# A change to a kernel

A Trainium2 kernel in raw Bass. Each change is traced through the code before it is run; then its result is given, and at the end why.

## The inputs

From the reference program:

~~~python
kernel_name = 'mk_gnn_resnorm_d4_gnn_r8_b9b66f'
~~~

The reference program's inputs, by name, type and shape:

~~~text
x: float32 [6250, 64]
src: int32 [200000]
dst: int32 [200000]
edge_attr_16: float32 [200000, 16]
edge_attr_64: float32 [200000, 64]
L0_gnn_We1: float32 [64, 64]
L0_gnn_be1: float32 [64]
L0_gnn_Wm1: float32 [64, 64]
L0_gnn_bm1: float32 [64]
L0_gnn_eps1: float32 [1]
L0_gnn_gamma1: float32 [64]
L0_gnn_beta1: float32 [64]
L0_gnn_We2: float32 [64, 64]
L0_gnn_be2: float32 [64]
L0_gnn_Wm2: float32 [64, 64]
L0_gnn_bm2: float32 [64]
L0_gnn_eps2: float32 [1]
L0_gnn_gamma2: float32 [64]
L0_gnn_beta2: float32 [64]
L1_gnn_w_i: float32 [64]
L1_gnn_w_j: float32 [64]
L3_gnn_W_e: float32 [16, 64]
L3_gnn_b_e: float32 [64]
L3_gnn_W_gin: float32 [64, 64]
L3_gnn_b_gin: float32 [64]
L3_gnn_gamma: float32 [64]
L3_gnn_beta: float32 [64]
~~~

## The kernel

This version passes the check below. Parts that the changes do not touch are left out, as marked.

~~~python
import concourse.bass as bass
from concourse import mybir
from contextlib import ExitStack
f32 = mybir.dt.float32
bf16 = mybir.dt.bfloat16
i32 = mybir.dt.int32
ALU = mybir.AluOpType
ACT = mybir.ActivationFunctionType
AX = mybir.AxisListType.X
P = 128
N = 6250
E = 200000
D = 64
D3 = 16
NT = -(-N // P)
NP = NT * P
LAST = N - (NT - 1) * P
C = 8
GE = C * P
RING = 4
G = -(-E // GE)
G += -G % RING
ROUNDS = G // RING
EP = G * GE
Q = G // 2
EPS = 1e-5
SLOPE = 0.01
ALPHA_TOTAL = 1.0 + 1.0 / 2.0 + 1.0 / 3.0
BANK = 512
def need(eng, sem, value):
# ... lines 31 to 42 stand in the diff
    def __init__(self, eng, sem):
        self.eng, self.sem, self.count = eng, sem, 0
    def then(self, instruction):
        instruction.then_inc(self.sem, 1)
        self.count += 1
        self.eng.wait_ge(self.sem, self.count)
def build_program(nc, x, src, dst, edge16, edge64, We2, be2, Wm2, bm2, eps2, gamma2, beta2,
                  w_i, w_j, W_e, b_e, W_gin, b_gin, gamma3, beta3, out):
    with ExitStack() as ctx:
        def sb(name, shape, dt=f32, where=ctx):
            return where.enter_context(nc.sbuf_tensor(name, shape, dt))
        def sem(name, where=ctx):
            return where.enter_context(nc.semaphore(name))
        bank = [ctx.enter_context(nc.psum_tensor(f"bank{j}", [P, BANK], f32)) for j in range(6)]
        wide = ctx.enter_context(nc.psum_tensor("wide", [P, 2 * BANK], f32))
        table = [x] + [nc.dram_tensor(f"table{n}", (NP, D), f32, kind="Internal").ap() for n in (1, 2, 3)]
        si_row = nc.dram_tensor("si_row", (NP,), f32, kind="Internal").ap()
        ident = sb("ident", [P, P])
        ones = sb("ones", [P, P])
        iota0 = sb("iota0", [P, P])
        iota = sb("iota", [P, P])
        real = sb("real", [P, 1])
        dst_rel = sb("dst_rel", [P, G * C])
        src_lo = sb("src_lo", [P, G * C])
# ... lines 67 to 73 stand in the diff
        out_deg = sb("out_deg", [P, NT])
        rows = sb("rows", [P, 2, NT, D])
        stat = sb("stat", [P, 8, NT])
        WeBD = sb("WeBD", [P, P])
        WmBD = sb("WmBD", [P, P])
        W3BD = sb("W3BD", [P, C * D])
        Wgin = sb("Wgin", [D, D])
        be_col = sb("be_col", [P, 1])
        bm_row = sb("bm_row", [1, C * D])
        eps_col = sb("eps_col", [P, 1])
        vec = {n: sb(n + "_b", [P, D]) for n in ("gamma2", "beta2", "w_i", "w_j", "b_e", "b_gin", "gamma3", "beta3")}
        with ExitStack() as ps:
            dst_i = sb("dst_i", [Q, 2 * GE], i32, ps)
            src_i = sb("src_i", [Q, 2 * GE], i32, ps)
            lo_i = sb("lo_i", [Q, 2 * GE], i32, ps)
            byrow = [sb(f"byrow{j}", [Q, 2 * GE], f32, ps) for j in range(3)]
            iota_i = sb("iota_i", [P, P + 1], i32, ps)
# ... lines 91 to 95 left out
            span_i = sb("span_i", [1, 1], i32, ps)
            s_idx, s_zero, s_w, s_iota, s_v = (sem(n, ps) for n in ("s_idx", "s_zero", "s_w", "s_iota", "s_v"))
            s_const, s_rows, s_turned, s_kept, s_ends, s_row1, s_diag, s_base = (
                sem(n, ps) for n in ("s_const", "s_rows", "s_turned", "s_kept", "s_ends", "s_row1", "s_diag", "s_base"))
            with nc.Block() as block:
                @block.sync
                def _(sp):
# ... lines 103 to 116 left out
                    for h in range(2):
                        at = slice(h * D, (h + 1) * D)
                        sp.dma_start(WeBD[at, at], We2).then_inc(s_w, 16)
                        sp.dma_start(WmBD[at, at], Wm2).then_inc(s_w, 16)
# ... lines 121 to 132 left out
                def _(dve):
# ... lines 134 to 138 left out
                    nc.vector.tensor_scalar(ident[:, :], iota0[:, :], part[:, 0:1], None, ALU.is_equal).then_inc(s_const, 1)
# ... lines 140 to 145 left out
                    two = byrow[0][:, :].rearrange("q (b e) -> q b e", b=2)
                    nc.vector.tensor_reduce(low[:, :], two, AX, ALU.min)
                    chain.then(nc.vector.tensor_reduce(high[:, :], two, AX, ALU.max))
                    chain.then(nc.vector.tensor_tensor(high[:, :], high[:, :], low[:, :], ALU.subtract))
                    for b in range(2):
                        last = nc.vector.tensor_scalar(diag[:, b, :], ident[0:Q, 0:Q], low[:, b:b + 1], None, ALU.mult)
# ... lines 152 to 160 left out
                    for j, kept in enumerate((dst_rel, src_lo, src_hi)):
# ... lines 162 to 175 left out
                def _(pe):
# ... lines 177 to 180 left out
                    for b in range(2):
                        nc.tensor.matmul(bank[4][0:1, b * P:b * P + Q], low[:, b:b + 1], ident[0:Q, 0:Q], start=True, stop=True)
                    for b in range(2):
                        last = nc.tensor.matmul(bank[4][0:1, (2 + b) * P:(2 + b) * P + Q], high[:, b:b + 1], ident[0:Q, 0:Q], start=True, stop=True)
# ... lines 185 to 188 left out
                    for j in range(3):
                        for b in range(2):
                            from_ = byrow[j][:, b * GE:(b + 1) * GE].rearrange("q (p c) -> q c p", c=C)
                            for h in range(2):
                                n = (j * 2 + b) * 2 + h
                                need(pe, s_kept, n - 1)
                                for c in range(4):
                                    last = nc.tensor.transpose(bank[n % 2][:, c * P:c * P + Q], from_[:, 4 * h + c, :], ident[0:Q, 0:Q])
                                last.then_inc(s_turned, 1)
        npasses = nc.values_load(passes[0:1, 0:1], min_val=1, max_val=NT)
        S = {n: sem(n) for n in (
            "attr_in", "idx_in", "gathered",
            "x_turned", "a_turned", "a_kept", "e_product", "e_done", "summed", "m_done", "m_product", "msg_done",
            "hot_done", "scattered", "added",
            "hist_done", "moved", "may_gather",
            "v_a", "v_b", "scaled", "keys_done", "masked", "keys_turned", "hot_turned", "hot_kept", "max_found",
# ... lines 205 to 218 stand in the diff
                def _(dve):
# ... lines 220 to 226 stand in the diff
                    for s in S.values():
                        sp.sem_clear(s)
                    for name in ("attr_in", "idx_in"):
                        for s in ring_sems[name]:
                            sp.sem_clear(s)
                @block.gpsimd
                def _(pool):
                    for s in ring_sems["gathered"]:
                        pool.wait_ge(s, 16 * C * ROUNDS)
# ... lines 236 to 238 left out
        def edge_loads(xg, idx, attr, attr_dram, width):
            idx_view = src.rearrange("(i r p c) -> i r p c", r=RING, p=P, c=C)
            attr_view = None if attr is None else attr_dram.rearrange("(i r p c) d -> i r p (c d)", r=RING, p=P, c=C)
            def program(sp, attr_used):
                def step(i, r):
# ... lines 244 to 248 left out
                over_groups(sp, step)
            return program
        def gathers(layer, xg, idx):
            def program(pool, rows_used):
                def step(i, r):
# ... lines 254 to 256 left out
                    for c in range(C):
                        nc.gpsimd.indirect_dma_start(xg[:, r, c, 0:D], None, table[layer][:, :],
                                                     bass.IndirectOffsetOnAxis(ap=idx[:, r, c:c + 1], axis=0),
                                                     ).then_inc(ring_sems["gathered"][r], 16)
                over_groups(pool, step)
            return program
        def one_hot(hot, i, r, ring=2):
            n = RING * i + r
# ... lines 265 to 273 stand in the diff
            attr = sb("attr", [P, RING, C * D], f32, ls)
            attrT = sb("attrT", [P, 4 * P], f32, ls)
            eaT = sb("eaT", [P, 4 * P], f32, ls)
            sumT = sb("sumT", [P, 4 * P], f32, ls)
            mT = sb("mT", [P, 2, 4 * P], f32, ls)
            msg = sb("msg", [P, 2, C, D], f32, ls)
            hot = sb("hot", [P, 2, C, P], f32, ls)
            lo_hot = sb("lo_hot", [P, 2, C, P], bf16, ls)
            hi_hot = sb("hi_hot", [P, 2, C, NT], bf16, ls)
            pA, pE, pM, pG = bank[0], bank[1], bank[2], bank[3]
# ... lines 284 to 286 left out
            with nc.Fori(0, npasses):
                with nc.Block() as block:
                    load = edge_loads(xg, idx, attr, edge64, C * D)
                    gather = gathers(0, xg, idx)
                    @block.sync
                    def _(sp):
                        load(sp, S["a_turned"])
# ... lines 294 to 297 left out
                    def _(pe):
# ... lines 299 to 306 left out
                        def scatter(n, b):
                            pe.wait_ge(S["msg_done"], n + 1)
                            pe.wait_ge(S["hot_done"], n + 1)
                            need(pe, S["added"], n)
                            for c in range(C):
                                last = nc.tensor.matmul(pG[0:D, 0:P], msg[:, b, c, :], hot[:, b, c, :], start=(c == 0), stop=(c == C - 1))
                            last.then_inc(S["scattered"], 1)
                        def step(i, r):
                            n, b = RING * i + r, r % 2
                            first = isinstance(n, int) and n == 0
                            pe.wait_ge(ring_sems["attr_in"][r], 16 * (i + 1))
                            need(pe, S["a_kept"], n)
                            for j in range(4):
                                last = nc.tensor.transpose(pA[:, j * P:(j + 1) * P], attr[:, r, j * P:(j + 1) * P], ident[:, :])
# ... lines 321 to 323 left out
                            for j in range(4):
                                last = nc.tensor.transpose(pX[b][:, j * P:(j + 1) * P],
                                                           xg[:, r, 2 * j:2 * j + 2, :].rearrange("p c d -> p (c d)"), ident[:, :])
# ... lines 327 to 339 left out
                        def tail():
                            message(G - 1, 1)
                            scatter(G - 1, 1)
                        over_groups(pe, step, tail)
                    @block.scalar
                    def _(act):
                        def messages(n, b):
                            act.wait_ge(S["m_product"], n + 1)
                            need(act, S["scattered"], n - 1)
                            nc.scalar.activation(msg[:, b].rearrange("p c d -> p (c d)"), pM[:, :], ACT.Silu).then_inc(S["msg_done"], 1)
                        def step(i, r):
                            n, b = RING * i + r, r % 2
                            act.wait_ge(S["a_turned"], n + 1)
                            need(act, S["e_product"], n)
                            nc.scalar.copy(attrT[:, :], pA[:, :]).then_inc(S["a_kept"], 1)
                            if not (isinstance(n, int) and n == 0):
                                messages(n - 1, 1 - b)
                            act.wait_ge(S["e_product"], n + 1)
                            need(act, S["summed"], n)
                            nc.scalar.activation(eaT[:, :], pE[:, :], ACT.Silu, bias=be_col[:, 0:1]).then_inc(S["e_done"], 1)
# ... lines 360 to 371 stand in the diff
                            need(dve, S["scattered"], n - 1)
                            one_hot(hot, i, r).then_inc(S["hot_done"], 1)
                            need(dve, S["hist_done"], n - 1)
                            nc.vector.tensor_tensor(lo_hot[:, b], iota0[:, :].unsqueeze(1).to_broadcast([P, C, P]),
                                                    src_lo[:, cols].unsqueeze(2).to_broadcast([P, C, P]), ALU.is_equal)
# ... lines 377 to 383 stand in the diff
                            nc.vector.tensor_tensor(sumT[:, :], pX[b][:, :], eaT[:, :], ALU.add).then_inc(S["summed"], 1)
# ... lines 385 to 391 stand in the diff
                need(pe, s_used, j - 1)
                for t in range(t0, min(t0 + per, NT)):
                    last = nc.tensor.transpose(bank[j % 2][:, (t - t0) * features:(t - t0 + 1) * features],
                                               node_sum[0:features, t * P:(t + 1) * P], ident[0:features, 0:features])
                last.then_inc(s_turn, 1)
        def read_tiles(dve, features, per, s_turn, s_used, use):
            for j, t0 in enumerate(range(0, NT, per)):
                dve.wait_ge(s_turn, j + 1)
# ... lines 400 to 406 left out
        def layer_norm(dve, chain, y, s_var, s_std, turn):
            mean, var = stat[:, 0, :], stat[:, 1, :]
            chain.then(nc.vector.tensor_reduce(mean, y, AX, ALU.add))
            chain.then(nc.vector.tensor_scalar(mean, mean, 1.0 / D, None, ALU.mult))
            chain.then(nc.vector.tensor_tensor(y, y, over_features(mean), ALU.subtract))
            chain.then(nc.vector.tensor_tensor(rows[:, 1], y, y, ALU.mult))
            chain.then(nc.vector.tensor_reduce(var, rows[:, 1], AX, ALU.add))
            nc.vector.tensor_scalar(var, var, 1.0 / D, EPS, ALU.mult, ALU.add).then_inc(s_var, 1)
            dve.wait_ge(s_std, turn)
            chain.then(nc.vector.reciprocal(var, var))
            chain.then(nc.vector.tensor_tensor(xn[:, :, :], y, over_features(var), ALU.mult))
        with ExitStack() as ls:
            names = ("s_v", "s_turn", "s_used", "s_part", "s_total", "s_var", "s_std", "s_table", "s_si", "s_siT", "s_siK",
                     "s_least", "s_leastT", "s_leastR", "s_leastB", "s_row")
            (s_v, s_turn, s_used, s_part, s_total, s_var, s_std, s_table, s_si, s_siT, s_siK,
             s_least, s_leastT, s_leastR, s_leastB, s_row) = (sem(n, ls) for n in names)
            max_row = sb("max_row", [P, NP + P], f32, ls)
            si_all = sb("si_all", [P, NP + P], f32, ls)
# ... lines 425 to 431 left out
            with nc.Block() as block:
                @block.tensor
                def _(pe):
# ... lines 435 to 438 left out
                    nc.tensor.transpose(bank[3][0:1, 0:P], least[:, :], ident[:, :]).then_inc(s_leastT, 1)
# ... lines 440 to 442 left out
                    nc.tensor.transpose(bank[5][0:NT, 0:P], stat[:, 2, :], ident[:, :]).then_inc(s_siT, 1)
# ... lines 444 to 450 left out
                def _(sp):
# ... lines 452 to 457 left out
                    sp.dma_start(si_all[:, 0:NP], si_row.partition_broadcast(P)).then_inc(s_row, 16)
                    sp.wait_ge(s_row, 48)
                @block.vector
                def _(dve):
                    chain = Chain(dve, s_v)
                    nc.vector.tensor_copy(out_deg[:, :], pH[:, 0:NT])
                    nc.vector.memset(max_row[:, :], 0.0)
                    nc.vector.memset(si_all[:, NP:NP + P], 0.0)
                    chain.then(nc.vector.tensor_scalar(eps1[:, :], eps_col[:, :], 1.0, None, ALU.add))
                    read_tiles(dve, D, 8, s_turn, s_used, lambda a, z, v: nc.vector.scalar_tensor_tensor(
                        out=y[:, a:z, :], in0=xn[:, a:z, :], scalar=eps1[:, 0:1], in1=v, op0=ALU.mult, op1=ALU.add))
                    dve.wait_ge(s_used, -(-NT // 8))
                    chain.then(nc.vector.tensor_scalar(y[:, NT - 1, :], y[:, NT - 1, :], real[:, 0:1], None, ALU.mult))
# ... lines 471 to 473 left out
                    chain.then(nc.vector.tensor_tensor(square, flat, flat, ALU.mult))
                    nc.vector.tensor_reduce(parts[:, 1:2], square, AX, ALU.add).then_inc(s_part, 1)
                    dve.wait_ge(s_total, 1)
                    chain.then(nc.vector.tensor_scalar(tot[:, 0:2], bank[2][:, 0:2], 1.0 / (N * D), None, ALU.mult))
                    chain.then(nc.vector.tensor_tensor(tot[:, 2:3], tot[:, 0:1], tot[:, 0:1], ALU.mult))
# ... lines 479 to 482 left out
                    chain.then(nc.vector.tensor_scalar(flat, flat, tot[:, 0:1], tot[:, 5:6], ALU.subtract, ALU.mult))
                    chain.then(nc.vector.tensor_tensor(y, y, over_tiles(vec["gamma2"][:, :]), ALU.mult))
# ... lines 485 to 489 left out
                    chain.then(nc.vector.tensor_tensor(y, xn[:, :, :], over_tiles(vec["w_j"][:, :]), ALU.mult))
# ... lines 491 to 494 left out
                    chain.then(nc.vector.tensor_tensor(y, xn[:, :, :], over_tiles(vec["w_i"][:, :]), ALU.mult))
# ... lines 496 to 501 left out
            xg = sb("xg1", [P, RING, C, D], f32, ls)
            idx = sb("idx1", [P, RING, C], i32, ls)
            hot = sb("hot1", [P, RING, C, P], f32, ls)
            prod = sb("prod", [P, C, D], f32, ls)
            sj = sb("sj", [P, C], f32, ls)
            key = sb("key", [P, RING, C], f32, ls)
            mask = sb("mask", [P, C, P], f32, ls)
            hotT = sb("hotT", [P, 2, C * P], f32, ls)
# ... lines 510 to 517 stand in the diff
            picked = sb("picked", [P, 2, P], f32, ls)
            cols2 = sb("cols2", [P, 2], f32, ls)
            ea = sb("ea", [P, C], f32, ls)
            eb = sb("eb", [P, C], f32, ls)
            ec = sb("ec", [P, C], f32, ls)
            ex = sb("ex", [P, C], f32, ls)
            msg = sb("msg1", [P, 2, C, D + 1], f32, ls)
            pO = wide
            pK = [bank[0], bank[1]]
            pR, pL, pG = bank[2], bank[3], bank[4]
            zero_state(1)
            with nc.Fori(0, npasses):
                with nc.Block() as block:
                    load = edge_loads(xg, idx, None, None, 0)
                    gather = gathers(1, xg, idx)
                    @block.sync
                    def _(sp):
                        load(sp, None)
# ... lines 536 to 538 left out
                    def reached(n, lag):
                        return not (isinstance(n, int) and n < lag)
                    @block.tensor
                    def _(pe):
# ... lines 543 to 549 left out
                        def turn_keys(n):
                            pe.wait_ge(S["masked"], n + 1)
                            need(pe, S["max_found"], n)
                            for c in range(C):
                                last = nc.tensor.transpose(pK[c // 4][:, (c % 4) * P:(c % 4 + 1) * P], mask[:, c, :], ident[:, :])
                            last.then_inc(S["keys_turned"], 1)
                        def scatter(n, r):
                            pe.wait_ge(S["msg_done"], n + 1)
                            need(pe, S["added"], n)
                            for c in range(C):
                                last = nc.tensor.matmul(pG[0:D + 1, 0:P], msg[:, r % 2, c, :], hot[:, r, c, :], start=(c == 0), stop=(c == C - 1))
                            last.then_inc(S["scattered"], 1)
                        def spread_max(n):
                            pe.wait_ge(S["diag_done"], n + 1)
                            need(pe, S["v_b"], n)
# ... lines 565 to 588 stand in the diff
                    @block.scalar
                    def _(act):
                        def exps(n):
                            act.wait_ge(S["factor_in"], n + 1)
                            need(act, S["scaled"], n)
                            nc.scalar.activation(fac[:, :], drop[:, :], ACT.Exp).then_inc(S["factor_done"], 1)
                            act.wait_ge(S["exp_in"], n + 1)
                            need(act, S["msg_done"], n)
                            nc.scalar.activation(ex[:, :], ec[:, :], ACT.Exp).then_inc(S["exp_done"], 1)
                        def step(i, r):
                            n = RING * i + r
                            if reached(n, 2):
# ... lines 601 to 607 left out
                            act.wait_ge(S["hot_turned"], n + 1)
                            need(act, S["looked_up"], n - 1)
                            for h in range(2):
                                last = nc.scalar.copy(hotT[:, r % 2, h * BANK:(h + 1) * BANK], pO[:, h * BANK:(h + 1) * BANK])
                            last.then_inc(S["hot_kept"], 1)
                        def tail():
                            exps(G - 2)
                            exps(G - 1)
# ... lines 616 to 639 stand in the diff
                            dve.wait_ge(S["v_a"], k + 4)
                            need(dve, S["looked_up"], n)
                            nc.vector.tensor_reduce(cols2[:, :], picked[:, :, :], AX, ALU.add).then_inc(S["cols_done"], 1)
                        def exponents(n, r):
                            k = 6 * n
                            dve.wait_ge(S["looked_up"], n + 1)
                            found = pL[:, 0:2 * C].rearrange("p (c k) -> p c k", k=2)
                            nc.vector.tensor_tensor(ea[:, :], found[:, :, 0], key[:, r, :], ALU.add).then_inc(S["v_a"], 1)
                            dve.wait_ge(S["v_a"], k + 5)
                            nc.vector.scalar_tensor_tensor(out=eb[:, :], in0=ea[:, :], scalar=SLOPE, in1=ea[:, :],
                                                           op0=ALU.mult, op1=ALU.max).then_inc(S["v_a"], 1)
# ... lines 651 to 661 stand in the diff
                            nc.vector.tensor_copy(msg[:, r % 2, :, D], ex[:, :])
                            nc.vector.tensor_tensor(msg[:, r % 2, :, 0:D], xg[:, r, :, :], ex[:, :].unsqueeze(2).to_broadcast([P, C, D]),
                                                    ALU.mult).then_inc(S["msg_done"], 1)
                        def maxima(n):
                            dve.wait_ge(S["keys_turned"], n + 1)
                            for h in range(2):
                                last = nc.vector.tensor_reduce(tops[:, h:h + 1], pK[h][:, :], AX, ALU.max)
                            last.then_inc(S["m_done"], 1)
                            dve.wait_ge(S["m_done"], n + 1)
                            nc.vector.tensor_tensor(top[:, 0:1], tops[:, 0:1], tops[:, 1:2], ALU.max).then_inc(S["max_found"], 1)
# ... lines 672 to 691 stand in the diff
                            dve.wait_ge(S["summed"], 2 * n + 1)
                            nc.vector.tensor_reduce(sj[:, :], prod[:, :, :], AX, ALU.add).then_inc(S["summed"], 1)
# ... lines 694 to 715 stand in the diff
                "n1_v", "n1_turn", "n1_used", "n1_var", "n1_std", "n1_table", "n1_store"))
            y, h = rows[:, 0], rows[:, 1]
            with nc.Block() as block:
                @block.tensor
                def _(pe):
                    transposes(pe, D + 1, 7, s_turn, s_used)
                @block.scalar
                def _(act):
# ... lines 724 to 733 left out
                def _(dve):
                    chain = Chain(dve, s_v)
                    def use(a, z, v):
                        chain.then(nc.vector.tensor_scalar(stat[:, 5, a:z], v[:, :, D], 1e-30, None, ALU.max))
                        chain.then(nc.vector.reciprocal(stat[:, 6, a:z], stat[:, 5, a:z]))
                        chain.then(nc.vector.tensor_tensor(y[:, a:z, :], v[:, :, 0:D], stat[:, 6, a:z].unsqueeze(2).to_broadcast([P, z - a, D]), ALU.mult))
# ... lines 740 to 747 left out
                    nc.vector.tensor_tensor(h, xn[:, :, :], over_features(stat[:, 4, :]), ALU.mult).then_inc(s_table, 1)
        with ExitStack() as ls:
            xg = sb("xg2", [P, RING, C, D + 1], f32, ls)
            idx = sb("idx2", [P, RING, C], i32, ls)
            hot = sb("hot2", [P, 2, C, P], f32, ls)
            pG2 = [bank[0], bank[1]]
# ... lines 754 to 758 left out
            with nc.Fori(0, npasses):
                with nc.Block() as block:
                    load = edge_loads(xg, idx, None, None, 0)
                    gather = gathers(2, xg, idx)
                    @block.sync
                    def _(sp):
                        load(sp, None)
# ... lines 766 to 769 left out
                    def _(pe):
                        def step(i, r):
                            n, b = RING * i + r, r % 2
                            pe.wait_ge(ring_sems["gathered"][r], 16 * C * (i + 1))
                            pe.wait_ge(S["hot_done"], n + 1)
                            need(pe, S["added"], n - 1)
                            for c in range(C):
                                last = nc.tensor.matmul(pG2[b][0:D + 1, 0:P], xg[:, r, c, :], hot[:, b, c, :], start=(c == 0), stop=(c == C - 1))
                            last.then_inc(S["scattered"], 1)
# ... lines 779 to 797 stand in the diff
                "n2_v", "n2_turn", "n2_used", "n2_var", "n2_std", "n2_table", "n2_store", "n2_deg"))
            y, h = rows[:, 0], rows[:, 1]
            in_deg = stat[:, 3, :]
            with nc.Block() as block:
                @block.tensor
                def _(pe):
                    transposes(pe, D + 1, 7, s_turn, s_used)
                @block.scalar
# ... lines 806 to 816 left out
                def _(dve):
# ... lines 818 to 826 left out
                    chain.then(nc.vector.tensor_tensor(y, y, over_features(stat[:, 4, :]), ALU.mult))
                    chain.then(nc.vector.scalar_tensor_tensor(out=y, in0=y, scalar=ALPHA_TOTAL, in1=xn[:, :, :], op0=ALU.mult, op1=ALU.add))
                    layer_norm(dve, chain, y, s_var, s_std, 2)
                    nc.vector.tensor_tensor(h, xn[:, :, :], over_tiles(vec["b_e"][:, :]), ALU.add).then_inc(s_table, 1)
        with ExitStack() as ls:
            xg = sb("xg3", [P, RING, C, D], f32, ls)
            idx = sb("idx3", [P, RING, C], i32, ls)
# ... lines 834 to 837 left out
            pA, pG = bank[0], bank[1]
            pE = [bank[2], bank[3]]
            zero_state(3)
            with nc.Fori(0, npasses):
                with nc.Block() as block:
                    load = edge_loads(xg, idx, attr, edge16, C * D3)
                    gather = gathers(3, xg, idx)
                    @block.sync
                    def _(sp):
                        load(sp, S["a_turned"])
# ... lines 848 to 851 left out
                    def _(pe):
                        def scatter(n, b):
                            pe.wait_ge(S["msg_done"], n + 1)
                            pe.wait_ge(S["hot_done"], n + 1)
                            need(pe, S["added"], n)
                            for c in range(C):
                                last = nc.tensor.matmul(pG[0:D, 0:P], msg[:, b, c, :], hot[:, b, c, :], start=(c == 0), stop=(c == C - 1))
                            last.then_inc(S["scattered"], 1)
                        def step(i, r):
# ... lines 861 to 863 left out
                            nc.tensor.transpose(pA[:, 0:P], attr[:, r, :], ident[:, :]).then_inc(S["a_turned"], 1)
                            if not (isinstance(n, int) and n == 0):
# ... lines 866 to 870 left out
                            nc.tensor.matmul(pE[b][:, :], ident[:, :], xg[:, r].rearrange("p c d -> p (c d)"),
                                             start=False, stop=True).then_inc(S["e_product"], 1)
                        over_groups(pe, step, lambda: scatter(G - 1, 1))
                    @block.scalar
                    def _(act):
                        def step(i, r):
                            n, b = RING * i + r, r % 2
                            act.wait_ge(S["a_turned"], n + 1)
                            need(act, S["e_product"], n)
                            nc.scalar.copy(attrT[:, :], pA[:, 0:P]).then_inc(S["a_kept"], 1)
                            act.wait_ge(S["e_product"], n + 1)
                            need(act, S["scattered"], n - 1)
                            nc.scalar.activation(msg[:, b].rearrange("p c d -> p (c d)"), pE[b][:, :], ACT.Relu).then_inc(S["msg_done"], 1)
# ... lines 884 to 902 stand in the diff
                "n3_v", "n3_turn", "n3_used", "n3_h", "n3_hused", "n3_part", "n3_total", "n3_var", "n3_std", "n3_out"))
            part = sb("n3_part_sb", [P, D], f32, ls)
            mean = sb("n3_mean", [P, D], f32, ls)
            var = sb("n3_var_sb", [P, D], f32, ls)
            std = sb("n3_std_sb", [P, D], f32, ls)
            y, z = rows[:, 0], rows[:, 1]
            by_feature = y.rearrange("p t d -> p d t")
            z_by_feature = z.rearrange("p t d -> p d t")
            with nc.Block() as block:
                @block.tensor
                def _(pe):
                    for j, t0 in enumerate(range(0, NT, 4)):
                        need(pe, s_used, j - 1)
                        for t in range(t0, min(t0 + 4, NT)):
                            last = nc.tensor.transpose(bank[j % 2][0:D, (t - t0) * P:(t - t0 + 1) * P], xn[:, t, :], ident[:, :])
                        last.then_inc(s_turn, 1)
                    pe.wait_ge(s_used, -(-NT // 4))
                    for j, t0 in enumerate(range(0, NT, 8)):
                        need(pe, s_hused, j - 1)
                        for t in range(t0, min(t0 + 8, NT)):
                            last = nc.tensor.matmul(bank[2 + j % 2][:, (t - t0) * D:(t - t0 + 1) * D], node_sum[0:D, t * P:(t + 1) * P],
# ... lines 924 to 936 left out
                def _(dve):
                    chain = Chain(dve, s_v)
                    for j, t0 in enumerate(range(0, NT, 4)):
                        dve.wait_ge(s_turn, j + 1)
                        cols = slice(t0 * P, min(t0 + 4, NT) * P)
                        nc.vector.tensor_tensor(node_sum[0:D, cols], node_sum[0:D, cols], bank[j % 2][0:D, 0:cols.stop - cols.start],
                                                ALU.add).then_inc(s_used, 1)
                    for j, t0 in enumerate(range(0, NT, 8)):
# ... lines 945 to 949 left out
                    chain.then(nc.vector.tensor_scalar(y[:, NT - 1, :], y[:, NT - 1, :], real[:, 0:1], None, ALU.mult))
                    nc.vector.tensor_reduce(part[:, :], by_feature, AX, ALU.add).then_inc(s_part, 1)
                    dve.wait_ge(s_total, 1)
                    chain.then(nc.vector.tensor_scalar(mean[:, :], bank[4][:, 0:D], 1.0 / N, None, ALU.mult))
                    chain.then(nc.vector.tensor_tensor(y, y, over_tiles(mean[:, :]), ALU.subtract))
                    chain.then(nc.vector.tensor_tensor(z, y, y, ALU.mult))
                    chain.then(nc.vector.tensor_scalar(z[:, NT - 1, :], z[:, NT - 1, :], real[:, 0:1], None, ALU.mult))
                    nc.vector.tensor_reduce(part[:, :], z_by_feature, AX, ALU.add).then_inc(s_part, 1)
                    dve.wait_ge(s_total, 2)
                    nc.vector.tensor_scalar(var[:, :], bank[5][:, 0:D], 1.0 / N, EPS, ALU.mult, ALU.add).then_inc(s_var, 1)
                    dve.wait_ge(s_std, 1)
                    chain.then(nc.vector.reciprocal(std[:, :], std[:, :]))
                    chain.then(nc.vector.tensor_tensor(std[:, :], std[:, :], vec["gamma3"][:, :], ALU.mult))
                    chain.then(nc.vector.tensor_tensor(y, y, over_tiles(std[:, :]), ALU.mult))
# ... lines 964 to 976 left out
def kernel(**inputs):
# ... lines 978 to 984 left out
    arrays = {
        "x": padded(inputs["x"], NP, 0),
# ... lines 987 to 998 left out
~~~

## The check

Each version is built for the chip and then run in the instruction-level simulator with its race detector on. The run must end, and the outputs must be finite and agree with the reference within bounds. A version can fail by a data race, a semaphore race, a deadlock, NaN or inf, wrong values, a read of memory that it has not written, or a refusal by the build. The simulator fills memory that was never written with NaN and refuses most reads of bytes that still belong to an earlier tile.

## Change 1, to the kernel above

~~~diff
--- before.py
+++ after.py
@@ -31,12 +31,16 @@
     if isinstance(value, int) and value <= 0:
         return
     eng.wait_ge(sem, value)
-def over_groups(eng, step, tail=None):
+def over_groups(eng, step, tail=None, begin=None):
+    begin = begin or (lambda i: None)
+    begin(0)
     for r in range(RING):
         step(0, r)
     with eng.Fori(1, ROUNDS) as i:
+        begin(i)
         for r in range(RING):
             step(i, r)
+    begin(ROUNDS)
     if tail is not None:
         tail()
 class Chain:
@@ -67,7 +71,7 @@
         src_hi = sb("src_hi", [P, G * C])
         start0 = sb("start0", [1, G])
         start_f = sb("start_f", [1, G])
-        start_i = sb("start_i", [1, G], i32)
+        start_i = sb("start_i", [1, 2, G + 2 * RING], i32)
         passes = sb("passes", [1, 1], i32)
         node_sum = sb("node_sum", [D + 1, NP + P])
         xn = sb("xn", [P, NT, D])
@@ -205,14 +209,21 @@
             "diag_done", "max_spread", "factor_in", "factor_done", "cols_done", "looked_up", "exp_in", "exp_done",
         )}
         ring_sems = {n: [sem(f"{n}{r}") for r in range(RING)] for n in ("attr_in", "idx_in", "gathered")}
+        LAGS = (1, 3)
+        def set_starts(start):
+            for k, lag in enumerate(LAGS):
+                nc.vector.tensor_copy(start_i[0:1, k, lag:lag + G], start[0:1, :])
         def zero_state(layer):
             with nc.Block() as block:
                 @block.vector
                 def _(dve):
                     nc.vector.memset(node_sum[:, :], 0.0)
+                    if layer == 0:
+                        nc.vector.memset(start_i[0:1, :, :], 0).then_inc(S["moved"], 1)
+                        dve.wait_ge(S["moved"], 1)
                     nc.vector.tensor_copy(iota[:, :], iota0[:, :])
                     nc.vector.tensor_copy(start_f[0:1, :], start0[0:1, :])
-                    nc.vector.tensor_copy(start_i[0:1, :], start0[0:1, :])
+                    set_starts(start0)
         def next_pass():
             with nc.Block() as block:
                 @block.vector
@@ -220,7 +231,7 @@
                     chain = Chain(dve, S["moved"])
                     nc.vector.tensor_scalar(iota[:, :], iota[:, :], float(P), None, ALU.add)
                     chain.then(nc.vector.tensor_scalar(start_f[0:1, :], start_f[0:1, :], float(P), float(NP), ALU.add, ALU.min))
-                    nc.vector.tensor_copy(start_i[0:1, :], start_f[0:1, :])
+                    set_starts(start_f)
             with nc.Block() as block:
                 @block.sync
                 def _(sp):
@@ -265,9 +276,16 @@
             col = dst_rel[:, bass.ds(n * C, C)] if not isinstance(n, int) else dst_rel[:, n * C:(n + 1) * C]
             return nc.vector.tensor_tensor(hot[:, r % ring], iota[:, :].unsqueeze(1).to_broadcast([P, C, P]),
                                            col.unsqueeze(2).to_broadcast([P, C, P]), ALU.is_equal)
-        def window(eng, n):
-            at = start_i[0:1, n:n + 1] if isinstance(n, int) else start_i[0:1, bass.ds(n, 1)]
-            return eng.value_load(at, min_val=0, max_val=NP)
+        class Windows:
+            def __init__(self, lag):
+                self.lag, self.count = lag, RING if lag == 1 else RING + 1
+            def load(self, i):
+                at = RING * i
+                cols = slice(at, at + self.count) if isinstance(at, int) else bass.ds(at, self.count)
+                self.held = nc.values_load_multi_w_load_instructions(
+                    start_i[0:1, LAGS.index(self.lag), cols], engines=(mybir.EngineType.DVE,), min_val=0, max_val=NP)[1]
+            def of(self, r, lag):
+                return bass.ds(self.held[r - lag + self.lag], P)
         with ExitStack() as ls:
             xg = sb("xg", [P, RING, C, D], f32, ls)
             idx = sb("idx", [P, RING, C], i32, ls)
@@ -360,12 +378,12 @@
                         over_groups(act, step, lambda: messages(G - 1, 1))
                     @block.vector
                     def _(dve):
-                        def add(n):
-                            w = window(dve, n)
+                        windows = Windows(1)
+                        def add(n, r):
+                            at = windows.of(r, 1)
                             dve.wait_ge(S["scattered"], n + 1)
                             need(dve, S["added"], n)
-                            nc.vector.tensor_tensor(node_sum[0:D, bass.ds(w, P)], node_sum[0:D, bass.ds(w, P)],
-                                                    pG[0:D, 0:P], ALU.add).then_inc(S["added"], 1)
+                            nc.vector.tensor_tensor(node_sum[0:D, at], node_sum[0:D, at], pG[0:D, 0:P], ALU.add).then_inc(S["added"], 1)
                         def step(i, r):
                             n, b = RING * i + r, r % 2
                             cols = bass.ds(n * C, C) if not isinstance(n, int) else slice(n * C, (n + 1) * C)
@@ -377,7 +395,7 @@
                             nc.vector.tensor_tensor(hi_hot[:, b], iota0[:, 0:NT].unsqueeze(1).to_broadcast([P, C, NT]),
                                                     src_hi[:, cols].unsqueeze(2).to_broadcast([P, C, NT]), ALU.is_equal).then_inc(S["keys_done"], 1)
                             if not (isinstance(n, int) and n == 0):
-                                add(n - 1)
+                                add(n - 1, r)
                             dve.wait_ge(S["x_turned"], n + 1)
                             dve.wait_ge(S["e_done"], n + 1)
                             need(dve, S["m_done"], n)
@@ -385,7 +403,7 @@
                             dve.wait_ge(S["summed"], n + 1)
                             need(dve, S["m_product"], n - 1)
                             nc.vector.tensor_scalar(mT[:, b, :], sumT[:, :], 0.0, None, ALU.max).then_inc(S["m_done"], 1)
-                        over_groups(dve, step, lambda: add(G - 1))
+                        over_groups(dve, step, lambda: add(G - 1, 0), windows.load)
                 next_pass()
         def transposes(pe, features, per, s_turn, s_used):
             for j, t0 in enumerate(range(0, NT, per)):
@@ -510,8 +528,7 @@
             tops = sb("tops", [P, 2], f32, ls)
             top = sb("top", [P, 1], f32, ls)
             topD = sb("topD", [P, P], f32, ls)
-            newmax = sb("newmax", [P, P], f32, ls)
-            sc = sb("sc", [P, 3, P], f32, ls)
+            sc = sb("sc", [P, 2, P], f32, ls)
             leaky = sb("leaky", [P, 2, P], f32, ls)
             drop = sb("drop", [P, P], f32, ls)
             fac = sb("fac", [P, P], f32, ls)
@@ -565,24 +582,24 @@
                             nc.tensor.matmul(pR[:, 0:P], ones[:, :], topD[:, :], start=True, stop=True).then_inc(S["max_spread"], 1)
                         def step(i, r):
                             n = RING * i + r
+                            if reached(n, 1):
+                                turn_keys(n - 1)
                             if reached(n, 2):
                                 look_up(n - 2, r % 2)
-                            if reached(n, 1):
-                                turn_keys(n - 1)
                             pe.wait_ge(S["hot_done"], n + 1)
                             need(pe, S["hot_kept"], n)
                             for c in range(C):
                                 last = nc.tensor.transpose(pO[:, c * P:(c + 1) * P], hot[:, r, c, :], ident[:, :])
                             last.then_inc(S["hot_turned"], 1)
+                            if reached(n, 1):
+                                spread_max(n - 1)
                             if reached(n, 2):
                                 scatter(n - 2, (r - 2) % RING)
-                            if reached(n, 1):
-                                spread_max(n - 1)
                         def tail():
+                            turn_keys(G - 1)
                             look_up(G - 2, 0)
-                            turn_keys(G - 1)
+                            spread_max(G - 1)
                             scatter(G - 2, (G - 2) % RING)
-                            spread_max(G - 1)
                             look_up(G - 1, 1)
                             scatter(G - 1, (G - 1) % RING)
                         over_groups(pe, step, tail)
@@ -616,24 +633,21 @@
                         over_groups(act, step, tail)
                     @block.vector
                     def _(dve):
-                        def scores(n):
-                            w = window(dve, n)
+                        windows = Windows(3)
+                        def scores(n, at):
                             k = 6 * n
                             dve.wait_ge(S["max_spread"], n + 1)
-                            at = bass.ds(w, P)
-                            nc.vector.tensor_tensor(newmax[:, :], max_row[:, at], pR[:, 0:P], ALU.max).then_inc(S["v_b"], 1)
-                            nc.vector.tensor_tensor(sc[:, 0, :], max_row[:, at], si_all[:, at], ALU.add)
-                            nc.vector.tensor_copy(sc[:, 1, :], si_all[:, at]).then_inc(S["v_a"], 1)
+                            nc.vector.tensor_tensor(sc[:, 0, :], max_row[:, at], si_all[:, at], ALU.add).then_inc(S["v_a"], 1)
+                            nc.vector.tensor_tensor(picked[:, 0, :], si_all[:, at], ident[:, :], ALU.mult)
+                            dve.wait_ge(S["v_a"], k + 1)
+                            nc.vector.tensor_tensor(max_row[:, at], max_row[:, at], pR[:, 0:P], ALU.max).then_inc(S["v_b"], 1)
                             dve.wait_ge(S["v_b"], n + 1)
-                            dve.wait_ge(S["v_a"], k + 1)
-                            nc.vector.tensor_tensor(sc[:, 2, :], newmax[:, :], sc[:, 1, :], ALU.add)
-                            nc.vector.tensor_copy(max_row[:, at], newmax[:, :]).then_inc(S["v_a"], 1)
+                            nc.vector.tensor_tensor(sc[:, 1, :], max_row[:, at], si_all[:, at], ALU.add).then_inc(S["v_a"], 1)
                             dve.wait_ge(S["v_a"], k + 2)
-                            two = sc[:, 0:3:2, :]
+                            two = sc[:, :, :]
                             nc.vector.scalar_tensor_tensor(out=leaky[:, :, :], in0=two, scalar=SLOPE, in1=two,
                                                            op0=ALU.mult, op1=ALU.max).then_inc(S["v_a"], 1)
                             dve.wait_ge(S["v_a"], k + 3)
-                            nc.vector.tensor_tensor(picked[:, 0, :], sc[:, 1, :], ident[:, :], ALU.mult)
                             nc.vector.tensor_tensor(picked[:, 1, :], leaky[:, 1, :], ident[:, :], ALU.mult).then_inc(S["v_a"], 1)
                             need(dve, S["factor_done"], n)
                             nc.vector.tensor_tensor(drop[:, :], leaky[:, 0, :], leaky[:, 1, :], ALU.subtract).then_inc(S["factor_in"], 1)
@@ -651,11 +665,10 @@
                             dve.wait_ge(S["v_a"], k + 6)
                             need(dve, S["exp_done"], n)
                             nc.vector.tensor_tensor(ec[:, :], eb[:, :], found[:, :, 1], ALU.subtract).then_inc(S["exp_in"], 1)
-                        def messages(n, r):
-                            w = window(dve, n)
+                        def messages(n, r, at):
                             dve.wait_ge(S["factor_done"], n + 1)
                             need(dve, S["added"], n)
-                            nc.vector.tensor_tensor(node_sum[:, bass.ds(w, P)], node_sum[:, bass.ds(w, P)], fac[0:D + 1, :],
+                            nc.vector.tensor_tensor(node_sum[:, at], node_sum[:, at], fac[0:D + 1, :],
                                                     ALU.mult).then_inc(S["scaled"], 1)
                             dve.wait_ge(S["exp_done"], n + 1)
                             need(dve, S["scattered"], n - 1)
@@ -672,20 +685,19 @@
                             dve.wait_ge(S["max_found"], n + 1)
                             need(dve, S["max_spread"], n)
                             nc.vector.tensor_scalar(topD[:, :], ident[:, :], top[:, 0:1], None, ALU.mult).then_inc(S["diag_done"], 1)
-                        def add(n):
-                            w = window(dve, n)
+                        def add(n, at):
                             dve.wait_ge(S["scattered"], n + 1)
                             dve.wait_ge(S["scaled"], n + 1)
-                            nc.vector.tensor_tensor(node_sum[:, bass.ds(w, P)], node_sum[:, bass.ds(w, P)],
+                            nc.vector.tensor_tensor(node_sum[:, at], node_sum[:, at],
                                                     pG[0:D + 1, 0:P], ALU.add).then_inc(S["added"], 1)
                         def step(i, r):
                             n = RING * i + r
                             if reached(n, 2):
-                                scores(n - 2)
+                                scores(n - 2, windows.of(r, 2))
                             need(dve, S["scattered"], n - 3)
                             one_hot(hot, i, r, RING).then_inc(S["hot_done"], 1)
-                            if reached(n, 2):
-                                exponents(n - 2, (r - 2) % RING)
+                            if reached(n, 3):
+                                add(n - 3, windows.of(r, 3))
                             dve.wait_ge(ring_sems["gathered"][r], 16 * C * (i + 1))
                             nc.vector.tensor_tensor(prod[:, :, :], xg[:, r, :, :], vec["w_j"][:, :].unsqueeze(1).to_broadcast([P, C, D]),
                                                     ALU.mult).then_inc(S["summed"], 1)
@@ -694,22 +706,23 @@
                             dve.wait_ge(S["summed"], 2 * n + 2)
                             nc.vector.tensor_scalar(key[:, r, :], sj[:, :], least[:, 0:1], None, ALU.subtract).then_inc(S["keys_done"], 1)
                             if reached(n, 2):
-                                messages(n - 2, (r - 2) % RING)
+                                exponents(n - 2, (r - 2) % RING)
                             if reached(n, 1):
                                 maxima(n - 1)
                             if reached(n, 2):
-                                add(n - 2)
+                                messages(n - 2, (r - 2) % RING, windows.of(r, 2))
                         def tail():
-                            scores(G - 2)
+                            scores(G - 2, windows.of(0, 2))
+                            add(G - 3, windows.of(0, 3))
                             exponents(G - 2, (G - 2) % RING)
-                            messages(G - 2, (G - 2) % RING)
                             maxima(G - 1)
-                            add(G - 2)
-                            scores(G - 1)
+                            messages(G - 2, (G - 2) % RING, windows.of(0, 2))
+                            scores(G - 1, windows.of(1, 2))
+                            add(G - 2, windows.of(1, 3))
                             exponents(G - 1, (G - 1) % RING)
-                            messages(G - 1, (G - 1) % RING)
-                            add(G - 1)
-                        over_groups(dve, step, tail)
+                            messages(G - 1, (G - 1) % RING, windows.of(1, 2))
+                            add(G - 1, windows.of(2, 3))
+                        over_groups(dve, step, tail, windows.load)
                 next_pass()
         with ExitStack() as ls:
             s_v, s_turn, s_used, s_var, s_std, s_table, s_store = (sem(n, ls) for n in (
@@ -779,19 +792,20 @@
                         over_groups(pe, step)
                     @block.vector
                     def _(dve):
-                        def add(n, b):
-                            w = window(dve, n)
+                        windows = Windows(1)
+                        def add(n, r):
+                            at = windows.of(r, 1)
                             dve.wait_ge(S["scattered"], n + 1)
                             need(dve, S["added"], n)
-                            nc.vector.tensor_tensor(node_sum[:, bass.ds(w, P)], node_sum[:, bass.ds(w, P)],
-                                                    pG2[b][0:D + 1, 0:P], ALU.add).then_inc(S["added"], 1)
+                            nc.vector.tensor_tensor(node_sum[:, at], node_sum[:, at], pG2[(r - 1) % 2][0:D + 1, 0:P],
+                                                    ALU.add).then_inc(S["added"], 1)
                         def step(i, r):
                             n, b = RING * i + r, r % 2
                             need(dve, S["scattered"], n - 1)
                             one_hot(hot, i, r).then_inc(S["hot_done"], 1)
                             if not (isinstance(n, int) and n == 0):
-                                add(n - 1, 1 - b)
-                        over_groups(dve, step, lambda: add(G - 1, 1))
+                                add(n - 1, r)
+                        over_groups(dve, step, lambda: add(G - 1, 0), windows.load)
                 next_pass()
         with ExitStack() as ls:
             s_v, s_turn, s_used, s_var, s_std, s_table, s_store, s_deg = (sem(n, ls) for n in (
@@ -884,19 +898,19 @@
                         over_groups(act, step)
                     @block.vector
                     def _(dve):
-                        def add(n):
-                            w = window(dve, n)
+                        windows = Windows(1)
+                        def add(n, r):
+                            at = windows.of(r, 1)
                             dve.wait_ge(S["scattered"], n + 1)
                             need(dve, S["added"], n)
-                            nc.vector.tensor_tensor(node_sum[0:D, bass.ds(w, P)], node_sum[0:D, bass.ds(w, P)],
-                                                    pG[0:D, 0:P], ALU.add).then_inc(S["added"], 1)
+                            nc.vector.tensor_tensor(node_sum[0:D, at], node_sum[0:D, at], pG[0:D, 0:P], ALU.add).then_inc(S["added"], 1)
                         def step(i, r):
                             n = RING * i + r
                             need(dve, S["scattered"], n - 1)
                             one_hot(hot, i, r).then_inc(S["hot_done"], 1)
                             if not (isinstance(n, int) and n == 0):
-                                add(n - 1)
-                        over_groups(dve, step, lambda: add(G - 1))
+                                add(n - 1, r)
+                        over_groups(dve, step, lambda: add(G - 1, 0), windows.load)
                 next_pass()
         with ExitStack() as ls:
             (s_v, s_turn, s_used, s_h, s_hused, s_part, s_total, s_var, s_std, s_out) = (sem(n, ls) for n in (
~~~

### Trace

1. The diff in order.
- `over_groups` gains `begin`, called with 0, with each `i`, and with ROUNDS before the tail.
- `start_i` becomes `[1, 2, G + 2 * RING]` i32.
- `set_starts` writes two shifted copies of the starts. `zero_state(0)` first memsets `start_i`, increments `S["moved"]` and waits on it.
- `next_pass` ends its Vector block with `set_starts(start_f)`.
- `window` becomes `Windows`, which loads 4 or 5 registers per round.
- Layer 0 `add` takes its offset from `windows.of(r, 1)`.
- Layer 1: `newmax` is dropped and `sc` has 2 planes. PE and DVE steps are reordered, and `add` lags by 3.
- Layers 2 and 3 take the lag-1 windows.

2. Constants: GE = 1024, and 200000/1024 rounds up to G = 196, a multiple of 4, so ROUNDS = 49. `start_i` has 204 columns per plane. Lag 1 fills columns 1..196 and lag 3 fills 3..198. Is any load out of range? At i = 49 the columns are 196..199 for count 4 and 196..200 for count 5, all below 204. Padding columns hold the 0 of the memset, which is inside `min_val=0, max_val=NP`. The memset happens only for layer 0, but later layers rewrite only columns 1..196 and 3..198, so the zeros stay.

3. Does each register hold the right group? `held[j]` at round i is group 4i + j − lag. For lag 1, `of(r, 1)` is `held[r]`, group 4i + r − 1, which is `n - 1`. For lag 3, `of(r, 2)` is `held[r + 1]`, group 4i + r − 2, and r = 3 uses index 4 of 5. `of(r, 3)` is `held[r]`, group n − 3. Tail at i = 49: `of(0, 2)` is 194 = G − 2, `of(0, 3)` is 193, `of(1, 2)` is 195, `of(1, 3)` is 194, `of(2, 3)` is 195. All match the groups named beside them. An offset of at most 6272 plus 128 fits `NP + P`.

4. Layer 2's bank: `pG2[(r - 1) % 2]` for group n − 1. At r = 0 it is bank 1, the odd slot of group n − 1. The tail's `add(G - 1, 0)` also takes slot 1, and 195 is odd. This agrees with PE's `pG2[b]`.

5. Layer 1, can PE and DVE block each other? At step n PE runs `turn_keys(n - 1)`, `look_up(n - 2)`, the transposes for n, `spread_max(n - 1)`, `scatter(n - 2)`. DVE runs `scores(n - 2)`, `one_hot` n, `add(n - 3)`, keys, `exponents(n - 2)`, `maxima(n - 1)`, `messages(n - 2)`. `scores(n - 2)` wants `max_spread` n − 1, issued in PE step n − 1. `add(n - 3)` wants `scattered` n − 2, the last item of PE step n − 1. That item wanted `msg_done` n − 2 from DVE step n − 1. `maxima(n - 1)` wants `keys_turned` n, the head of PE step n. `spread_max(n - 1)` wants `diag_done` n, from the `maxima` just named, and `v_b` n − 1, from `scores(n - 2)`. `scatter(n - 2)` wants `added` n − 2, from `add(n - 3)`. No cycle appears in the printed lines, and the tail keeps the same order.

6. Layer 1, data between DVE instructions. `v_a` rises at `sc[:, 0]`, `sc[:, 1]`, `leaky` and `picked[:, 1]`, four times, then twice in `exponents`: six per group, which matches `k = 6 * n` and the waits k+1 to k+6. `max_row` is overwritten after `v_a` k+1 and read again after `v_b` n+1. `picked[:, 0]` is issued ahead of instructions whose increments are awaited. `node_sum` alternates: `add` waits for `scaled` n+1 and `messages` for `added` n, so 193's add precedes 194's scaling. `pG` in bank 4 is held by `need(pe, S["added"], n)`. `hot` has ring 4, and `need(dve, S["scattered"], n - 3)` frees group n − 4. This layer closes.

7. The memset in `zero_state(0)`: `memset(start_i...).then_inc(S["moved"], 1)` then `dve.wait_ge(S["moved"], 1)`. `S["moved"]` starts at 0, goes to 1, the wait passes, and the copies follow a finished memset. Locally ordered. Which value does `moved` carry afterwards? It is 1.

8. Who else uses `moved`? In `next_pass`, `chain = Chain(dve, S["moved"])` builds a fresh object with `self.count = 0`. `chain.then` does `then_inc(self.sem, 1)`, sets count to 1, then `wait_ge(self.sem, self.count)`, that is `wait_ge(moved, 1)`. Is `moved` cleared between `zero_state(0)` and this first `next_pass`? The printed `sem_clear(s)` over `S.values()` stands in the second Block of `next_pass`, after the chain. No printed line between them clears it; some layer-0 lines are left out, and the verdict rests on the printed clears.

9. First pass of layer 0 by hand. `moved` = 1 on entry to `next_pass`. `tensor_scalar(iota...)` is issued, then `tensor_scalar(start_f[0:1, :], start_f[0:1, :], float(P), float(NP), ...)` with an increment that will take `moved` to 2. `wait_ge(moved, 1)` is already met by the memset's old increment, so it does not hold for the `start_f` write. Next, `set_starts(start_f)` issues two copies reading `start_f[0:1, :]`, all 196 columns just written.

10. Does Vector queue order cover that read? The Trainium skill's VectorE page says the per-instruction drain does not make a same-engine read after a write safe; stale reads were measured with consecutive instructions and no semaphore. No instruction stands between the write and the first copy, and the wait is stale. The second copy reads the same bytes.

11. Later passes: after the first `next_pass`, `sem_clear` sets `moved` to 0, so passes 1 onward and layers 1 to 3 have a working wait. Only the first pass of layer 0 carries the offset. The loop body runs at least once, so the path is always taken.

12. Could this instead be a semaphore race? Both increments come from DVE, and the memset's is awaited before anything later issues. The wait at 1 is always met by that one increment, and the clear sits in a later Block. The wait is determinate, but for the wrong event.

13. Ranking: no refusal or deadlock showed in steps 2 to 6. The unordered write and read of `start_f` on DVE in the first `next_pass` occurs on every schedule. The forecast is a data race there, with wrong window starts only a later consequence.

Verdict before the run: it fails with a data race (chance of passing: 6 in 100).

### Result

The version failed with a data race.

~~~text
RaceCondition: Single-core race (core 0)
READ(start_f) without proper synchronization with prior op WRITE(start_f) which is DVE instruction #1217, but this READ is only synchronized with DVE instructions through #1215.
Prior Instruction I-1397 : DVE TensorScalarPtr out=[dt.float32@start_f_set:[[196, 1], [1, 196]]] in=[dt.float32@start_f_set:[[196, 1], [1, 196]], 128, 6272] op0=AluOpType.add reverse0=False op1=AluOpType.min reverse1=False apply_transpose=False is_tensor_scalar_addr=False is_scalar_tensor_tensor=False is_tensor_tensor_scan=False negate_second_output=False  update:S[moved]++1
Current Instruction I-1399 : DVE TensorCopy wait:S[moved]>=1 out=[dt.int32@start_i_set+1:[[408, 1], [1, 196]]] in=[dt.float32@start_f_set:[[196, 1], [1, 196]]] 
~~~

## Trying a fix

Steps 8 to 10 found it: the `S[moved]>=1` on I-1399 is met by the layer-0 memset, so it does not cover I-1397, DVE instruction #1217. The memset needs a semaphore of its own, which leaves `moved` at 0 for `Chain` without depending on the pass.

~~~diff
--- before.py
+++ after.py
@@ -208,4 +208,5 @@
             "v_a", "v_b", "scaled", "keys_done", "masked", "keys_turned", "hot_turned", "hot_kept", "max_found",
             "diag_done", "max_spread", "factor_in", "factor_done", "cols_done", "looked_up", "exp_in", "exp_done",
+            "starts_zeroed",
         )}
         ring_sems = {n: [sem(f"{n}{r}") for r in range(RING)] for n in ("attr_in", "idx_in", "gathered")}
@@ -220,6 +221,6 @@
                     nc.vector.memset(node_sum[:, :], 0.0)
                     if layer == 0:
-                        nc.vector.memset(start_i[0:1, :, :], 0).then_inc(S["moved"], 1)
-                        dve.wait_ge(S["moved"], 1)
+                        nc.vector.memset(start_i[0:1, :, :], 0).then_inc(S["starts_zeroed"], 1)
+                        dve.wait_ge(S["starts_zeroed"], 1)
                     nc.vector.tensor_copy(iota[:, :], iota0[:, :])
                     nc.vector.tensor_copy(start_f[0:1, :], start0[0:1, :])
~~~

`moved` is now 0 at the first `next_pass`, so the wait at 1 counts the write of `start_f`. The memset stays ordered before the copies by `starts_zeroed`, used once and cleared with the rest of `S`. It costs one more semaphore, and the total is not printed. The larger risk is a fault in the reordered layer 1, which the run had not reached; the trace found its order closed, so a pass is likely. Chance of passing: 84 in 100.

The patched version passed the check.

The pass confirms that a separate count for the memset closes the race, and that the check finds nothing further, the reordered layer 1 included; the patched version was not run on a chip. It is a cure: `Chain`'s wait at 1 again stands for the `start_f` write. All of the change stays, at the price of one more semaphore.

## Why change 1 failed

The rule is in the code: `Chain` counts from zero, so its semaphore has to be at zero when the chain's first counted instruction is issued, and the printed `sem_clear` over `S.values()` comes only in a later Block. In the kernel before the change no printed line incremented `moved` ahead of the first `next_pass`, so a wait for 1 meant the `start_f` write.

The Trainium skill's VectorE page states that the drain does not make a same-engine read after a write safe, so the hazard is real on a chip; the failing version was not run on one.

The trace in hindsight. The forecast of a data race was right, and steps 7 to 10 decided it. Step 8 rested partly on left-out lines; the failing run bears out that none clears `moved` before the first `next_pass`.

To carry over. When a change adds an increment to an existing semaphore, find every later helper that counts that semaphore from zero, and check that a clear lies between the new increment and the helper's first counted instruction, or that the helper's count starts from the value the semaphore then holds.
